# A change to a kernel

A Trainium2 kernel in Tile for eight cores. Each change is traced through the code before it is run; then its result is given, and at the end why.

## The inputs

From the reference program:

~~~python
kernel_name = 'mk_pixart_seq_d1_seqx_r2_87c654'
~~~

The reference program's inputs, by name, type and shape, before any split over the cores:

~~~text
x: bfloat16 [16, 224, 512]
cond_1024: bfloat16 [16, 512]
ctx_1024: bfloat16 [16, 750, 512]
L0_xcond_W_mod: bfloat16 [512, 3072]
L0_xcond_b_mod: bfloat16 [3072]
L0_xcond_W_qkv: bfloat16 [512, 1536]
L0_xcond_b_qkv: bfloat16 [1536]
L0_xcond_W_proj: bfloat16 [512, 512]
L0_xcond_b_proj: bfloat16 [512]
L0_xcond_W_qc: bfloat16 [512, 512]
L0_xcond_b_qc: bfloat16 [512]
L0_xcond_W_kvc: bfloat16 [512, 1024]
L0_xcond_b_kvc: bfloat16 [1024]
L0_xcond_W_cproj: bfloat16 [512, 512]
L0_xcond_b_cproj: bfloat16 [512]
L0_xcond_W_mlp1: bfloat16 [512, 2048]
L0_xcond_b_mlp1: bfloat16 [2048]
L0_xcond_W_mlp2: bfloat16 [2048, 512]
L0_xcond_b_mlp2: bfloat16 [512]
~~~

## The kernel

This version passes the check below.

~~~python
import concourse.bass as bass
import concourse.tile as tile
from concourse import mybir
from concourse.masks import make_identity
from concourse.replica_groups import get_cc_xor_peer_info
BF = mybir.dt.bfloat16
F32 = mybir.dt.float32
AF = mybir.ActivationFunctionType
OP = mybir.AluOpType
PRE = "L0_xcond_"
R8 = ("core_a", "core_b", "hbm")
GROUPS = [list(range(8))]
N = 224
S = 750
KT = 125
HD = 32
SC = HD ** -0.5
def input_shard_spec():
    return {
        "x": (R8, None, None),
        "ctx_1024": (R8, None, None),
        PRE + "W_mod": (None, R8),
        PRE + "b_mod": (R8,),
    }
def kernel(tc, ins, outs):
    nc = tc.nc
    out = outs[0]
    w = {k[len(PRE):]: v for k, v in ins.items() if k.startswith(PRE)}
    x_in, c_in, ctx_in = ins["x"], ins["cond_1024"], ins["ctx_1024"]
    V, A, G, T = nc.vector, nc.scalar, nc.gpsimd, nc.tensor
    ET = mybir.EngineType
    with tc.tile_pool(name="per", bufs=1) as P, \
            tc.tile_pool(name="ov", bufs=1) as OV, \
            tc.tile_pool(name="wk", bufs=2) as K, \
            tc.tile_pool(name="pt", bufs=1) as PTP, \
            tc.psum_pool(name="psS", bufs=2) as psS, \
            tc.psum_pool(name="psO", bufs=1) as psO, \
            tc.psum_pool(name="psD", bufs=3) as psD:
        gated = []
        def load(dst, src, gate=True):
            i = nc.sync.dma_start(out=dst, in_=src)
            if gate:
                gated.append(i)
        c16 = OV.tile([16, 512], BF, name="c16", offset=49152)
        load(c16[:], c_in[:, :], False)
        Wmod = OV.tile([128, 4, 384], BF, name="Wmod", offset=49152 + 1024)
        load(Wmod[:], w["W_mod"][:, :].rearrange("(kc p) n -> p kc n", p=128), False)
        rows = P.tile([32, 128], BF, name="rows")
        rmod = P.tile([3, 128], BF, name="rmod")
        r128 = lambda ap: ap.rearrange("(r p) -> r p", p=128)
        A.dma_start(out=rmod[:], in_=r128(w["b_mod"][:]))
        A.dma_start(out=rows[0:4, :], in_=r128(w["b_qkv"][0:512]))
        A.dma_start(out=rows[4:8, :], in_=r128(w["b_qkv"][1024:1536]))
        A.dma_start(out=rows[8:12, :], in_=r128(w["b_qc"][:]))
        A.dma_start(out=rows[12:16, :], in_=r128(w["b_kvc"][512:1024]))
        A.dma_start(out=rows[16:32, :], in_=r128(w["b_mlp1"][:]))
        ctx_sb = [[OV.tile([KT, 3, 512], BF, name=f"ctx{b}{h}", offset=6144 * b + 3072 * h) for h in range(2)] for b in range(2)]
        def load_ctx(b, h, gate):
            load(ctx_sb[b][h][:], ctx_in[b, :, :].rearrange("(p t) d -> p t d", t=6)[:, 3 * h:3 * h + 3, :], gate)
        x_sb = [P.tile([128, 2, 512], BF, name=f"x_sb{b}") for b in range(2)]
        def load_x(b, gate):
            load(x_sb[b][:, 0, :], x_in[b, 0:128, :], gate)
            load(x_sb[b][:, 1, :], x_in[b, 96:224, :], gate)
        def wload(name, c0, c1, offset=None, gate=True):
            kin = w[name].shape[0] // 128
            if offset is None:
                t = P.tile([128, kin, c1 - c0], BF, name=f"w_{name}{c0}")
            else:
                t = OV.tile([128, kin, c1 - c0], BF, name=f"w_{name}{c0}", offset=offset)
            load(t[:], w[name][:, c0:c1].rearrange("(kc p) n -> p kc n", p=128), gate)
            return t
        load_ctx(0, 0, False)
        load_x(0, False)
        Wkc = wload("W_kvc", 0, 512, 24576, False)
        load_ctx(0, 1, False)
        Wqk = wload("W_qkv", 0, 1024, 32768)
        Wv = wload("W_qkv", 1024, 1536, 32768 + 8192)
        Wvc = wload("W_kvc", 512, 1024, 24576 + 4096)
        load_x(1, True)
        Wproj = wload("W_proj", 0, 512)
        brow = P.tile([128, 3, 512], BF, name="brow")
        for i, n in enumerate(("b_proj", "b_cproj", "b_mlp2")):
            load(brow[:, i, :], w[n][:].partition_broadcast(128))
        Wqc = wload("W_qc", 0, 512)
        load_ctx(1, 0, True)
        load_ctx(1, 1, True)
        Wcproj = wload("W_cproj", 0, 512)
        Wm1 = wload("W_mlp1", 0, 2048)
        Wm2 = wload("W_mlp2", 0, 512)
        ident = P.tile([128, 128], BF, name="ident")
        make_identity(nc, ident[:])
        mhalf = P.tile([128, 4], F32, name="mhalf")
        V.memset(mhalf[:], -0.5)
        ones = P.tile([128, 1], BF, name="ones")
        V.memset(ones[:], 1.0)
        flag = P.tile([1, 1], mybir.dt.int32, name="flag")
        rdall = P.tile([128, 16, 8], F32, name="rdall")
        tasks, avail = [], {}
        def add(name, cost, needs, fn, lat=0, **eng):
            tasks.append((name, cost, needs, fn, lat, eng))
        zeros = []
        def zero(name, needs, fn, lat=0, **eng):
            zeros.append((name, 0, needs, fn, lat, eng))
        clk = {"pe": 0, "act": 0, "dve": 0, "pool": 0, "open": 0}
        def run_tasks():
            todo = zeros + tasks
            zeros.clear()
            tasks.clear()
            while todo:
                best = None
                for i, (name, cost, needs, fn, lat, eng) in enumerate(todo):
                    if any(n not in avail for n in needs) or lat < 0 and name[-1] == "_" and clk["open"] > 1:
                        continue
                    t = max([avail[n] for n in needs], default=0)
                    if best is None or t < best[0]:
                        best = (t, i)
                    if t <= clk["pe"] + (250 if name[0] == "A" else 0):
                        best = (t, i)
                        break
                assert best is not None, [x[0] for x in todo][:5]
                name, cost, needs, fn, lat, eng = todo.pop(best[1])
                clk["pe"] = max(clk["pe"], best[0]) + cost
                fn()
                if name[-1] == "_" and name[:3] != "pp1":
                    clk["open"] += 1
                if name + "_" in avail and name[:3] != "pp1":
                    clk["open"] -= 1
                if name == "m2000" or name == "m2010":
                    clk["open"] += 1
                if name == "m2007" or name == "m2017":
                    clk["open"] -= 1
                end = clk["pe"]
                for e in ("dve", "act", "pool"):
                    if eng.get(e):
                        clk[e] = max(clk[e], clk["pe"] + 150) + eng[e]
                        end = max(end, clk[e] + 150)
                if "chain" in eng:
                    e, c = eng["chain"]
                    clk[e] = max(clk[e], end) + c
                    end = clk[e] + 150
                avail.setdefault(name, end + lat)
        def rstd_nmr(mv, n, np_, part=0, made=None):
            if part == 2:
                V.scalar_tensor_tensor(out=made[1][:np_], in0=mv[:np_, :, 0], scalar=-1.0, in1=made[0][:np_], op0=OP.mult, op1=OP.mult)
                return made
            ve = K.tile([128, n], F32, name="ve", tag=f"ve{n}", bufs=4)
            rs = K.tile([128, n], F32, name="rs", tag=f"rs{n}", bufs=6)
            nm = K.tile([128, n], F32, name="nm", tag=f"nm{n}", bufs=6)
            V.tensor_scalar(out=ve[:np_], in0=mv[:np_, :, 1], scalar1=1e-6, scalar2=None, op0=OP.add)
            G.tensor_tensor(out=rs[:np_], in0=ve[:np_], in1=mhalf[:np_, :n], op=OP.pow)
            if part == 1:
                return rs, nm
            V.scalar_tensor_tensor(out=nm[:np_], in0=mv[:np_, :, 0], scalar=-1.0, in1=rs[:np_], op0=OP.mult, op1=OP.mult)
            return rs, nm
        def stats(src, mv, i, np_):
            st = K.tile([128, 6], F32, name="st", tag="st", bufs=6)
            V.bn_stats(st[:np_], src)
            V.bn_aggr(mv[:np_, i, :], st[:np_])
        lns = {}
        def ln_a(key, srcs):
            n = len(srcs)
            mv = K.tile([128, n, 2], F32, name="mv", tag=f"mv{n}", bufs=4)
            sts = [K.tile([128, 6], F32, name="st", tag="st", bufs=6) for _ in srcs]
            for i, src in enumerate(srcs):
                V.bn_stats(sts[i][:], src)
            for i in range(n):
                V.bn_aggr(mv[:, i, :], sts[i][:])
            lns[key] = (mv, srcs, rstd_nmr(mv, n, 128, 1))
        def ln_b(key):
            mv, srcs, made = lns.pop(key)
            n = len(srcs)
            rs = made[0]
            res = []
            for i, src in enumerate(srcs):
                xn = K.tile([128, 512], BF, name="xn", tag="xn", bufs=4)
                V.tensor_scalar(out=xn[:], in0=src, scalar1=mv[:, i, 0:1], scalar2=rs[:, i:i + 1], op0=OP.subtract, op1=OP.mult)
                res.append(xn)
            return res
        pTs = {}
        LO = (0, 96)
        WD = (96, 128)
        def transp_tile(xn, t, key):
            if t == 0:
                pTs[key] = psD.tile([128, 4, N], BF, name="pT", tag="d")
            for kc in range(4):
                T.transpose(pTs[key][:, kc, LO[t]:LO[t] + WD[t]], xn[:, kc * 128:(kc + 1) * 128], ident[:, 0:WD[t]])
            return pTs[key]
        st_ = {}
        def mod_a():
            pt = psD.tile([128, 4, 16], BF, name="pst", tag="d")
            for kc in range(4):
                T.transpose(pt[:, kc, :], c16[:, kc * 128:(kc + 1) * 128], ident[:16, :16])
            st_["c"] = [K.tile([128, 6], F32, name="st", tag="st", bufs=6) for _ in range(3)]
            V.bn_stats(st_["c"][0][:KT], ctx_sb[0][0][:, 0, :])
            th = K.tile([128, 4, 16], F32, name="th", tag="th", bufs=1)
            A.activation(th[:], pt[:], AF.Tanh, scale=0.5)
            sT = P.tile([128, 4, 16], BF, name="sT")
            V.scalar_tensor_tensor(out=sT[:], in0=th[:], scalar=1.0, in1=pt[:], op0=OP.add, op1=OP.mult)
            st_["sT"] = sT
        vecT = P.tile([128, 32], F32, name="vecT")
        bq, bv, bqc, bvc, bm1 = (vecT[:, a:b] for a, b in ((0, 4), (4, 8), (8, 12), (12, 16), (16, 32)))
        mod_src = P.tile([128, 8, 3, 2], F32, name="mod_src")
        modT = P.tile([128, 8, 6], F32, name="modT")
        modS = P.tile([128, 24, 2], F32, name="modS")
        modB = P.tile([128, 24, 2], BF, name="modB")
        vecB = P.tile([128, 32], BF, name="vecB")
        bm1h = P.tile([128, 16], F32, name="bm1h")
        sc1 = P.tile([128, 2, 4, 2], F32, name="sc1")
        def mod_v():
            pv = psD.tile([128, 32], BF, name="psv", tag="d")
            T.transpose(pv[:], rows[:], ident[:32, :32])
            V.tensor_copy(vecT[:], pv[:])
            A.copy(vecB[:], pv[:])
            V.tensor_scalar(out=bm1h[:], in0=vecT[:, 16:32], scalar1=0.5, scalar2=None, op0=OP.mult)
        def mod_b():
            pm = psD.tile([128, 3, 16], F32, name="psm", tag="d")
            pb = psD.tile([128, 4], BF, name="psb", tag="d")
            T.transpose(pb[:, 0:3], rmod[:], ident[:3, :3])
            bmod = K.tile([128, 3], F32, name="bmod", tag="bmod", bufs=1)
            V.tensor_copy(bmod[:], pb[:, 0:3])
            V.bn_stats(st_["c"][1][:KT], ctx_sb[0][0][:, 1, :])
            for m in range(3):
                for kc in range(4):
                    T.matmul(pm[:, m, :], lhsT=Wmod[:, kc, m * 128:(m + 1) * 128], rhs=st_["sT"][:, kc, :], start=kc == 0, stop=kc == 3)
            for m in range(3):
                li = V.tensor_scalar(out=mod_src[:, :, m, :], in0=pm[:, m, :].rearrange("p (d b) -> p d b", b=2),
                                     scalar1=0.5, scalar2=bmod[:, m:m + 1], op0=OP.mult, op1=OP.add)
            V.bn_stats(st_["c"][2][:KT], ctx_sb[0][0][:, 2, :])
            st_["mvc"] = K.tile([128, 3, 2], F32, name="mvc", tag="mvc", bufs=4)
            for j in range(3):
                V.bn_aggr(st_["mvc"][:KT, j, :], st_["c"][j][:KT])
            for g_ in gated:
                tc.add_manual_dep(g_.ins, li.ins.name, mybir.DependencyInfo(mybir.DependencyClass.Sync, mybir.DependencyReason.DATA), reason="the exchange goes first")
            with tc.collective(replica_groups=GROUPS, shared_outs=[modT[:]], sems=1) as cc:
                inc = cc.remote_dma_broadcast_einops(modT[:], mod_src[:].rearrange("p d m b -> p d (m b)"),
                                                     remote_sem=cc.sems[0], rearrange="R P S F -> S P R F")
                cc.wait_inc(cc.sems[0], inc, acquire=[modT[:]])
        def mod_c():
            V.tensor_copy(modS[:], modT[:].rearrange("p r (m b) -> p (r m) b", b=2))
            V.tensor_scalar(out=sc1[:, 0], in0=modS[:, 4:8, :], scalar1=1.0, scalar2=None, op0=OP.add)
            V.tensor_scalar(out=sc1[:, 1], in0=modS[:, 16:20, :], scalar1=1.0, scalar2=None, op0=OP.add)
            G.tensor_copy(modB[:], modS[:])
        def modulate(pT, dst, b, si, shift0, act):
            for kc in range(4):
                if kc in act:
                    A.activation(dst[:, kc, :], pT[:, kc, :], AF.Identity, bias=modS[:, shift0 + kc, b:b + 1], scale=sc1[:, si, kc, b:b + 1])
                else:
                    V.tensor_scalar(out=dst[:, kc, :], in0=pT[:, kc, :], scalar1=sc1[:, si, kc, b:b + 1],
                                    scalar2=modS[:, shift0 + kc, b:b + 1], op0=OP.mult, op1=OP.add)
        x1 = [[P.tile([128, 512], F32, name=f"x1{b}{t}") for t in range(2)] for b in range(2)]
        gate_a = [P.tile([128, 512], BF, name=f"ga{b}") for b in range(2)]
        gate_m = [P.tile([128, 512], BF, name=f"gm{b}") for b in range(2)]
        Wpg = [P.tile([128, 4, 512], BF, name=f"Wpg{b}") for b in range(2)]
        bp = P.tile([128, 2, 512], F32, name="bp")
        gbm = [P.tile([128, 512], F32, name=f"gbm{b}") for b in range(2)]
        def row_bcast(cols, dst):
            pg = psD.tile([128, 512], F32, name="pg", tag="d")
            for kc in range(4):
                T.matmul(pg[:, kc * 128:(kc + 1) * 128], lhsT=cols[:, kc:kc + 1].broadcast_to([128, 128]), rhs=ident[:], start=True, stop=True)
            A.copy(dst, pg[:])
        def vproj(bvcol, W, i):
            pb = psD.tile([128, 512], F32, name="pb", tag="d")
            for kc in range(4):
                T.matmul(pb[:], lhsT=bvcol[:, kc:kc + 1].broadcast_to([128, 128]), rhs=W[:, kc, :], start=kc == 0, stop=kc == 3)
            V.tensor_tensor(out=bp[:, i, :], in0=pb[:], in1=brow[:, i, :], op=OP.add)
        def gate_task(b):
            V.tensor_tensor(out=Wpg[b][:], in0=Wproj[:], in1=gate_a[b][:].unsqueeze(1).broadcast_to([128, 4, 512]), op=OP.mult)
        def x1_init(b):
            gb = gbm[b]
            G.tensor_tensor(out=gb[:], in0=gate_a[b][:], in1=bp[:, 0, :], op=OP.mult)
            for t in range(2):
                G.tensor_tensor(out=x1[b][t][:], in0=x_sb[b][:, t, :], in1=gb[:], op=OP.add)
        ctxT = [OV.tile([128, 4, S], BF, name=f"ctxT{b}", offset=12288 + 6016 * b) for b in range(2)]
        kcT = [P.tile([128, 4, S], BF, name=f"kcT{b}") for b in range(2)]
        vc = [P.tile([KT, 6, 16, 33], BF, name=f"vc{b}") for b in range(2)]
        cns = {}
        def ctx_stats(b, h):
            mv = K.tile([128, 3, 2], F32, name="mvc", tag="mvc", bufs=4)
            sts = [K.tile([128, 6], F32, name="st", tag="st", bufs=6) for _ in range(3)]
            for j in range(3):
                V.bn_stats(sts[j][:KT], ctx_sb[b][h][:, j, :])
            for j in range(3):
                V.bn_aggr(mv[:KT, j, :], sts[j][:KT])
            return mv
        def ctx_apply(b, h, rn):
            rs, nm = rn
            for j in range(3):
                t = h * 3 + j
                cn = K.tile([128, 512], BF, name="cn", tag="cn", bufs=6)
                if b == 0 and j == 1:
                    A.activation(cn[:KT], ctx_sb[b][h][:, j, :], AF.Identity, bias=nm[:KT, j:j + 1], scale=rs[:KT, j:j + 1])
                else:
                    e = V if (b, j) in ((0, 0), (1, 2)) else G
                    e.tensor_scalar(out=cn[:KT], in0=ctx_sb[b][h][:, j, :], scalar1=rs[:KT, j:j + 1], scalar2=nm[:KT, j:j + 1], op0=OP.mult, op1=OP.add)
                cns[b, t] = cn
        def ctx_norm(b):
            for h in range(2):
                ctx_apply(b, h, rstd_nmr(ctx_stats(b, h), 3, KT))
        def ctx_T(b, t):
            pT = psD.tile([128, 4, 128], BF, name="pcT", tag="d")
            for kc in range(4):
                T.transpose(pT[:, kc, 0:KT], cns[b, t][:KT, kc * 128:(kc + 1) * 128], ident[:KT, :KT])
            (A.copy if t % 2 == 0 else V.tensor_copy)(ctxT[b][:, :, t * KT:(t + 1) * KT], pT[:, :, 0:KT])
        part = {}
        def ctx_k(b, m, hf, half):
            if half != 1:
                part["k", b, m, hf] = psD.tile([128, 375], F32, name="pk", tag="d")
            pk = part["k", b, m, hf]
            for kc in ((0, 1), (2, 3), (0, 1, 2, 3))[half]:
                T.matmul(pk[:], lhsT=Wkc[:, kc, m * 128:(m + 1) * 128], rhs=ctxT[b][:, kc, hf * 375:(hf + 1) * 375], start=kc == 0, stop=kc == 3)
            if half:
                A.copy(kcT[b][:, m, hf * 375:(hf + 1) * 375], pk[:])
        def ctx_v(b, t, half):
            if half == 0:
                part["v", b, t] = psD.tile([KT, 512], F32, name="pvv", tag="d")
            pv_ = part["v", b, t]
            for kc in (2 * half, 2 * half + 1):
                T.matmul(pv_[:], lhsT=ctxT[b][:, kc, t * KT:(t + 1) * KT], rhs=Wvc[:, kc, :], start=kc == 0, stop=kc == 3)
            if half:
                (A.copy if b == 0 or t % 2 else V.tensor_copy)(vc[b][:, t, :, 0:32], pv_[:].rearrange("p (h d) -> p h d", d=32))
        hT = [OV.tile([128, 4, N], BF, name=f"hT{b}", offset=45056 + 1792 * b) for b in range(2)]
        qT = [P.tile([128, 4, N], BF, name=f"qT{b}") for b in range(2)]
        kT = [P.tile([128, 4, N], BF, name=f"kT{b}") for b in range(2)]
        v1 = [P.tile([112, 2, 16, 33], BF, name=f"v1{b}") for b in range(2)]
        xns = {}
        def x_T(b, t):
            pT = transp_tile(xns[b, t], t, ("x", b))
            if t == 1:
                modulate(pT, hT[b], b, 0, 0, ())
        def proj_T(dst, W, col0, src, bias, mp):
            pq = psD.tile([128, 2, N], F32, name="pq", tag="d")
            for j in range(2):
                c0 = col0 + (mp * 2 + j) * 128
                for kc in range(4):
                    T.matmul(pq[:, j, :], lhsT=W[:, kc, c0:c0 + 128], rhs=src[:, kc, :], start=kc == 0, stop=kc == 3)
            if bias is None:
                A.copy(dst[:, mp * 2:mp * 2 + 2, :], pq[:])
            else:
                V.tensor_tensor(out=dst[:, mp * 2:mp * 2 + 2, :], in0=pq[:],
                                in1=bias[:, mp * 2:mp * 2 + 2].unsqueeze(2).broadcast_to([128, 2, N]), op=OP.add)
        def self_v(b, t):
            pv_ = psD.tile([112, 512], F32, name="pv1", tag="d")
            for kc in range(4):
                T.matmul(pv_[:], lhsT=hT[b][:, kc, t * 112:(t + 1) * 112], rhs=Wv[:, kc, :], start=kc == 0, stop=kc == 3)
            A.copy(v1[b][:, t, :, 0:32], pv_[:].rearrange("p (h d) -> p h d", d=32))
        qcT = [P.tile([128, 4, N], BF, name=f"qcT{b}") for b in range(2)]
        operands = {("s", b): (qT[b], kT[b], v1[b], 112, 2) for b in range(2)}
        operands.update({("c", b): (qcT[b], kcT[b], vc[b], KT, 6) for b in range(2)})
        ats, pos = {}, {}
        def normalise(po, at, g, rd):
            V.reciprocal(rd.rearrange("p (t h) -> p t h", h=4), po[:, :, :, 32])
            V.tensor_tensor(out=at[:, :, g * 128:(g + 1) * 128].rearrange("p t (h d) -> p t h d", d=32), in0=po[:, :, :, 0:32],
                            in1=rd.rearrange("p (t h) -> p t h", h=4).unsqueeze(3).broadcast_to([128, 2, 4, 32]), op=OP.mult)
        def at_tile(kind, b):
            ats[kind, b] = K.tile([128, 2, 512], BF, name="at", tag="at")
            return ats[kind, b]
        def scores(kind, b, g, r, hps=(0, 1)):
            q, k, vv, kt, nkt = operands[kind, b]
            sp = {hp: psS.tile([128, 2, 512], F32, name="sp", tag="sp") for hp in hps}
            for c in range(2):
                for hp in hps:
                    for h in (2 * hp, 2 * hp + 1):
                        T.matmul(sp[hp][:kt, h % 2, c * N:(c + 1) * N],
                                 lhsT=k[h * 32:(h + 1) * 32, g, (2 * r + c) * kt:(2 * r + c + 1) * kt],
                                 rhs=q[h * 32:(h + 1) * 32, g, :], start=True, stop=True)
            pts = {}
            for hp in hps:
                PT = PTP.tile([128, 2, 2 * N], BF, name="PT", tag="PT", bufs=4)
                A.activation(PT[:kt], sp[hp][:kt, :, 0:2 * N], AF.Exp, scale=SC)
                pts[hp] = PT
            return pts
        def values(kind, b, g, r, pts, hps=(0, 1)):
            q, k, vv, kt, nkt = operands[kind, b]
            first = r == 0 and hps[0] == 0
            if first:
                pos[0] = psO.tile([128, 2, 4, 33], F32, name="po", tag="po")
                if g == 0:
                    at_tile(kind, b)
            po = pos[0]
            for hp in hps:
                for h in (2 * hp, 2 * hp + 1):
                    for c in range(2):
                        for t in range(2):
                            T.matmul(po[:, t, h, :], lhsT=pts[hp][:kt, h % 2, c * N + t * 96:c * N + t * 96 + 128],
                                     rhs=vv[:, 2 * r + c, g * 4 + h, :], start=first,
                                     stop=(r == nkt // 2 - 1 and c == 1), skip_group_check=True)
                            first = False
            if r == nkt // 2 - 1 and hps[-1] == 1:
                normalise(po, ats[kind, b], g, rdall[:, (4 if kind == "c" else 0) + b * 8 + g, :])
                clk["dve"] = max(clk["dve"], clk["pe"] + 200) + 520
                avail[f"at{kind}{b}{g}"] = clk["dve"] + 150
        def range_count():
            rd = rdall[:].rearrange("p a b -> p (a b)")
            lo = K.tile([128, 128], BF, name="lo", tag="lo", bufs=1)
            ok = K.tile([128, 128], BF, name="ok", tag="ok", bufs=1)
            cnt = K.tile([128, 1], F32, name="cnt", tag="cnt", bufs=1)
            cb = K.tile([128, 1], BF, name="cb", tag="cb", bufs=1)
            V.tensor_scalar(out=lo[:], in0=rd, scalar1=1e-30, scalar2=None, op0=OP.is_ge)
            V.scalar_tensor_tensor(out=ok[:], in0=rd, scalar=1e20, in1=lo[:], op0=OP.is_le, op1=OP.mult)
            V.tensor_reduce(out=cnt[:], in_=ok[:], op=OP.add, axis=mybir.AxisListType.X)
            V.tensor_copy(cb[:], cnt[:])
            cbs[0] = cb
        cbs = {}
        def range_check():
            cb = cbs[0]
            pf = psD.tile([1, 1], F32, name="pf", tag="d")
            T.matmul(pf[:], lhsT=cb[:], rhs=ones[:], start=True, stop=True)
            V.tensor_scalar(out=flag[:], in0=pf[:], scalar1=-1.0, scalar2=16384.0, op0=OP.mult, op1=OP.add)
        def safe_attention(kind, b):
            q, k, vv, kt, nkt = operands[kind, b]
            at = at_tile(kind, b)
            nb = 1 if kind == "s" else 2
            w = kt * nkt // nb
            for g in range(4):
                po = psO.tile([128, 2, 4, 33], F32, name="po", tag="po")
                first = True
                for h in range(4):
                    for t in range(2):
                        sp = psS.tile([128, 2, 512], F32, name="sps", tag="sp")
                        for j in range(nb):
                            T.matmul(sp[:, j, 0:w], lhsT=q[h * 32:(h + 1) * 32, g, t * 96:t * 96 + 128],
                                     rhs=k[h * 32:(h + 1) * 32, g, j * w:(j + 1) * w], start=True, stop=True)
                        mx = K.tile([128, 1], F32, name="mx", tag="mx")
                        V.tensor_reduce(out=mx[:], in_=sp[:, 0:nb, 0:w], op=OP.max, axis=mybir.AxisListType.XY)
                        V.tensor_scalar(out=mx[:], in0=mx[:], scalar1=-SC, scalar2=None, op0=OP.mult)
                        pr = OV.tile([128, 750], BF, name="pr", offset=4096)
                        A.activation(pr[:, 0:kt * nkt].rearrange("p (j c) -> p j c", j=nb), sp[:, 0:nb, 0:w], AF.Exp, bias=mx[:, 0:1], scale=SC)
                        pt = psD.tile([128, 6, 128], BF, name="ptr", tag="d")
                        for c in range(nkt):
                            T.transpose(pt[:kt, c, :], pr[:, c * kt:(c + 1) * kt], ident[:])
                        PT = PTP.tile([128, 6, 128], BF, name="PTs", tag="PT", bufs=4)
                        V.tensor_copy(PT[:kt, 0:nkt, :], pt[:kt, 0:nkt, :])
                        for c in range(nkt):
                            T.matmul(po[:, t, h, :], lhsT=PT[:kt, c, :], rhs=vv[:, c, g * 4 + h, :], start=first, stop=c == nkt - 1, skip_group_check=True)
                            first = False
                normalise(po, at, g, rdall[:, g, :])
        def recompute():
            for b in range(2):
                x1_init(b)
                G.tensor_tensor(out=gbm[b][:], in0=gate_m[b][:], in1=brow[:, 2, :], op=OP.mult)
                safe_attention("s", b)
                for g in range(4):
                    at_T("s", b, g)
                for t in range(2):
                    mid_proj(b, t, 0)
                    mid_proj(b, t, 1)
                    mid_norm(b, t)
                    mid_add(b, t)
                    mid_T(b, t)
                for mp in range(2):
                    proj_T(qcT[b], Wqc, 0, qns[b], bqc, mp)
                safe_attention("c", b)
                for g in range(4):
                    at_T("c", b, g)
                for t in range(2):
                    post_proj(b, t, 0)
                    post_proj(b, t, 1)
                    post_norm(b, t)
                    post_add(b, t)
                    post_T(b, t)
                for mp in range(8):
                    mlp1(b, mp)
                    if b == 0:
                        cubic0(mp)
                        gelu0(mp)
            for t in range(2):
                for q in range(8):
                    mlp2(t, q)
                mlp_out(t)
        def add_attention(kind, b, after):
            rounds = operands[kind, b][4] // 2
            hold = {}
            n = rounds * 4
            for i in range(n + 1):
                g, r = divmod(i, rounds)
                needs = list(after) if i == 0 else []
                if i < n:
                    needs += [f"q{kind}{b}{g // 2}"] + ([f"ks{b}{g // 2}"] if kind == "s" else [f"kc{b}{g}", f"kc{b}{g}a"])
                if i:
                    needs += [f"E{kind}{b}{i - 1}"]
                    rp = (i - 1) % rounds
                    needs += [f"v{kind}{b}{2 * rp}", f"v{kind}{b}{2 * rp + 1}"]
                def fn(i=i, g=g, r=r, hps=(0, 1)):
                    if i < n:
                        hold.setdefault(i, {}).update(scores(kind, b, g, r, hps))
                        for hp in hps:
                            clk["act"] = max(clk["act"], clk["pe"] - 200 * len(hps) * (i > 0) + 150) + 800
                            avail[f"E{kind}{b}{i}" + "x" * (hp == 0)] = clk["act"] + 100
                    if i:
                        gp, rp = divmod(i - 1, rounds)
                        values(kind, b, gp, rp, hold[i - 1], hps)
                name = f"A{kind}{b}{i}"
                if (kind, b) == ("c", 1) and i >= 5:
                    half = 250 * (i < n) + 230
                    add(name + "x", half, [x if x != f"E{kind}{b}{i - 1}" else x + "x" for x in needs], lambda fn=fn: fn(hps=(0,)))
                    add(name, half, needs + [name + "x"], lambda fn=fn: fn(hps=(1,)))
                else:
                    add(name, 450 * (i < n) + 400 * (i > 0), needs, fn, 0)
            return [f"A{kind}{b}{n}"]
        aTs, qns = {}, {}
        def at_T(kind, b, g):
            if g == 0:
                aTs[kind, b] = K.tile([128, 4, N], BF, name="aT", tag="aT")
            pT = psD.tile([128, N], BF, name="paT", tag="d")
            at = ats[kind, b]
            for t in range(2):
                T.transpose(pT[:, LO[t]:LO[t] + WD[t]], at[:, t, g * 128:(g + 1) * 128], ident[:, 0:WD[t]])
            V.tensor_copy(aTs[kind, b][:, g, :], pT[:])
        def out_proj(key, aT, W, dst, t, half):
            if half == 0:
                part[key] = psD.tile([128, 512], F32, name="pp", tag="d") if key[:2] != ("p", 1) else psS.tile([128, 2, 512], F32, name="pps", tag="sp")[:, 0]
            pp = part[key]
            for kc in ((0, 1, 2), (3,))[half]:
                T.matmul(pp[:, :], lhsT=aT[:, kc, t * 96:t * 96 + 128], rhs=W[:, kc, :], start=kc == 0, stop=kc == 3)
            if half:
                V.tensor_tensor(out=dst[:], in0=pp[:, :], in1=dst[:], op=OP.add)
        def mid_proj(b, t, half):
            out_proj(("m", b, t), aTs["s", b], Wpg[b], x1[b][t], t, half)
            if half:
                ln_a(("m", b, t), [x1[b][t][:]])
        def mid_norm(b, t):
            xns["m", b, t], = ln_b(("m", b, t))
        def mid_add(b, t):
            G.tensor_tensor(out=x1[b][t][:], in0=x1[b][t][:], in1=bp[:, 1, :], op=OP.add)
        def mid_T(b, t):
            pT = transp_tile(xns["m", b, t], t, ("m", b))
            if t == 1:
                qns[b] = K.tile([128, 4, N], BF, name="qn", tag="qn")
                V.tensor_copy(qns[b][:], pT[:])
        h2T = [P.tile([128, 4, N], BF, name=f"h2T{b}") for b in range(2)]
        hid = [OV.tile([128, 16, N], BF, name=f"hid{b}", offset=32768 + 7168 * b) for b in range(2)]
        def gatem_task(b):
            row_bcast(modB[:, 20:24, b], gate_m[b][:])
            G.tensor_tensor(out=gbm[b][:], in0=gate_m[b][:], in1=brow[:, 2, :], op=OP.mult)
        def post_proj(b, t, half):
            out_proj(("p", b, t), aTs["c", b], Wcproj, x1[b][t], t, half)
            if half:
                ln_a(("p", b, t), [x1[b][t][:]])
        def post_norm(b, t):
            xns["p", b, t], = ln_b(("p", b, t))
        def post_add(b, t):
            G.tensor_tensor(out=x1[b][t][:], in0=x1[b][t][:], in1=gbm[b][:], op=OP.add)
        def post_T(b, t):
            pT = transp_tile(xns["p", b, t], t, ("p", b))
            if t == 1:
                modulate(pT, h2T[b], b, 1, 12, ())
        def mlp1(b, mp):
            if b:
                ph = psS.tile([128, 2, 512], F32, name="ph", tag="sp")[:, 0]
            else:
                ph = psD.tile([128, 512], F32, name="ph0", tag="d")
            for j in range(2):
                m = mp * 2 + j
                for kc in range(4):
                    T.matmul(ph[:, j * N:(j + 1) * N], lhsT=Wm1[:, kc, m * 128:(m + 1) * 128], rhs=h2T[b][:, kc, :], start=kc == 0, stop=kc == 3)
            if b:
                for j in range(2):
                    m = mp * 2 + j
                    A.activation(hid[b][:, m, :], ph[:, j * N:(j + 1) * N], AF.Gelu_apprx_tanh, bias=bm1[:, m:m + 1])
                return
            xh = OV.tile([128, 2, N], F32, name="xh", offset=1792 * (mp % 4))
            u = OV.tile([128, 2, N], F32, name="u", offset=1792 * (4 + mp % 2))
            V.scalar_tensor_tensor(out=xh[:], in0=ph[:, 0:2 * N].rearrange("p (j n) -> p j n", j=2), scalar=0.5,
                                   in1=bm1h[:, mp * 2:mp * 2 + 2].unsqueeze(2).broadcast_to([128, 2, N]), op0=OP.mult, op1=OP.add)
            G.tensor_tensor(out=u[:], in0=xh[:], in1=xh[:], op=OP.mult)
            xus[mp] = xh, u
        xus = {}
        def cubic0(mp):
            xh, u = xus[mp]
            V.scalar_tensor_tensor(out=u[:], in0=u[:], scalar=0.25 / 0.044715, in1=xh[:], op0=OP.add, op1=OP.mult)
        def gelu0(mp):
            xh, u = xus.pop(mp)
            A.activation(u[:], u[:], AF.Tanh, scale=8 * 0.044715 * 0.7978845608028654)
            V.scalar_tensor_tensor(out=hid[0][:, 2 * mp:2 * mp + 2, :], in0=u[:], scalar=1.0, in1=xh[:], op0=OP.add, op1=OP.mult)
        PIECES = ((0, 0, 0, 512), (0, 1, 0, 512), (1, 0, 0, 256), (1, 0, 256, 256), (1, 1, 0, 256), (1, 1, 256, 256))
        ys = [OV.tile([128, cw], BF, name=f"ys{i}", offset=49152 + 2048 * b + 1024 * t + 2 * c0) for i, (b, t, c0, cw) in enumerate(PIECES)]
        pys = {}
        def mlp2(i, q):
            b, t, c0, cw = PIECES[i]
            if q == 0:
                pys[i] = psD.tile([128, cw], F32, name="py", tag="d")
            for kc in range(q * 2, q * 2 + 2):
                T.matmul(pys[i][:], lhsT=hid[b][:, kc, t * 96:t * 96 + 128], rhs=Wm2[:, kc, c0:c0 + cw], start=kc == 0, stop=kc == 15)
        def mlp_out(i):
            b, t, c0, cw = PIECES[i]
            yt = OV.tile([128, cw], F32, name=f"yt{i}", offset=47104 + 4 * c0)
            V.tensor_tensor(out=yt[:], in0=pys[i][:], in1=gate_m[b][:, c0:c0 + cw], op=OP.mult)
            V.tensor_tensor(out=ys[i][:], in0=yt[:], in1=x1[b][t][:, c0:c0 + cw], op=OP.add)
        avail.update(mod=10500, L_wkc=7500, L_wqk=12000, L_wv=13600, L_wvc=15200, L_x1=16000, L_wp=17600, L_br=18800, L_wqc=20400,
                     L_ctx1=22700, L_wcp=24300, L_wm=37000, xn0=10000)
        def add_mid(b):
            for g in range(4):
                add(f"aTs{b}{g}", 140, [f"ats{b}{g}"], lambda g=g: at_T("s", b, g), dve=200)
            for t in range(2):
                add(f"mp{b}{t}_", 790, [f"aTs{b}{g}" for g in range(4)] + [f"wpg{b}"], lambda t=t: mid_proj(b, t, 0), -10**6)
            for t in range(2):
                add(f"mp{b}{t}", 265, [f"aTs{b}3", f"mp{b}{t}_", f"x1i{b}", "bp1"], lambda t=t: mid_proj(b, t, 1), 200, dve=1550, chain=("pool", 505))
                zero(f"mn{b}{t}", [f"mp{b}{t}"], lambda t=t: mid_norm(b, t), dve=520)
                zero(f"mx{b}{t}", [f"mn{b}{t}"], lambda t=t: mid_add(b, t), pool=1107)
            for t in range(2):
                add(f"mT{b}{t}", 270, [f"mn{b}{t}"] + [f"mT{b}0"] * t, lambda t=t: mid_T(b, t), dve=480 * t)
            for mp in range(2):
                add(f"qc{b}{mp}", 920, [f"mT{b}0", f"mT{b}1", "L_wqc"], lambda mp=mp: proj_T(qcT[b], Wqc, 0, qns[b], bqc, mp), dve=535)
        def add_post(b):
            for g in range(4):
                add(f"aTc{b}{g}", 140, [f"atc{b}{g}"], lambda g=g: at_T("c", b, g), dve=200)
            for t in range(2):
                add(f"pp{b}{t}_", 790, [f"aTc{b}{g}" for g in range(4 - b)] + ["Ac112"] * b + [f"gm{b}", "L_wcp"], lambda t=t: post_proj(b, t, 0), -10**6)
            for t in range(2):
                add(f"pp{b}{t}", 265, [f"aTc{b}3", f"pp{b}{t}_"], lambda t=t: post_proj(b, t, 1), 200, dve=1550, chain=("pool", 505))
                zero(f"pn{b}{t}", [f"pp{b}{t}"], lambda t=t: post_norm(b, t), dve=520)
                zero(f"px{b}{t}", [f"pn{b}{t}"], lambda t=t: post_add(b, t), pool=1107)
            for t in range(2):
                add(f"pT{b}{t}", 270, [f"pn{b}{t}"] + [f"pT{b}0"] * t, lambda t=t: post_T(b, t), dve=1220 * t)
        def add_qkv(b):
            for t in range(2 * b):
                add(f"xT{b}{t}", 270, ["xn0" if b == 0 else "x_norm1", "mod"] + [f"xT{b}0"] * t, lambda t=t: x_T(b, t), dve=1220 * t)
            h = [f"xT{b}0", f"xT{b}1"]
            for mp in range(2):
                add(f"qs{b}{mp}", 920, h + ["L_wqk"], lambda mp=mp: proj_T(qT[b], Wqk, 0, hT[b], bq, mp), dve=535)
                add(f"ks{b}{mp}", 920, h + ["L_wqk"], lambda mp=mp: proj_T(kT[b], Wqk, 512, hT[b], None, mp), act=430)
                if mp == 0:
                    for t in range(2):
                        add(f"vs{b}{t}", 1050, h + ["L_wv"], lambda t=t: self_v(b, t), act=500)
        def add_ctx_T(b):
            for t in range(6):
                add(f"cT{b}{t}", 270, ["cn00" if b == 0 else f"cn1{t // 3}"], lambda t=t: ctx_T(b, t), **({"act": 468} if t % 2 == 0 else {"dve": 325}))
        def add_k(b, ms, hfs):
            for m in ms:
                for hf in hfs:
                    nm = f"kc{b}{m}" if hf else f"kc{b}{m}a"
                    add(nm + "_", 385, [f"cT{b}{t}" for t in range(3 * hf, 3 * hf + 3)] + ["L_wkc"], lambda m=m, hf=hf: ctx_k(b, m, hf, 0), -10**6)
                    add(nm, 385, [nm + "_"], lambda m=m, hf=hf: ctx_k(b, m, hf, 1), act=370)
        def add_v(b):
            for t in range(6):
                add(f"vc{b}{t}_", 525, [f"cT{b}{t}", "L_wvc"], lambda t=t: ctx_v(b, t, 0), -10**6)
                add(f"vc{b}{t}", 525, [f"vc{b}{t}_"], lambda t=t: ctx_v(b, t, 1), **({"act": 500} if b == 0 or t % 2 else {"dve": 600}))
        with tc.manual_schedule(engines={ET.PE, ET.Activation, ET.DVE, ET.Pool}):
            mod_a()
            mod_b()
            for b in range(2):
                G.memset(v1[b][:, :, :, 32:33], 1.0)
                G.memset(vc[b][:, :, :, 32:33], 1.0)
            rnc = rstd_nmr(st_["mvc"], 3, KT, 1)
            mvx = K.tile([128, 2, 2], F32, name="mvx", tag="mvx", bufs=1)
            stx = [K.tile([128, 6], F32, name="st", tag="st", bufs=6) for _ in range(2)]
            V.bn_stats(stx[0][:], x_sb[0][:, 0, :])
            rstd_nmr(st_["mvc"], 3, KT, 2, rnc)
            ctx_apply(0, 0, rnc)
            V.bn_stats(stx[1][:], x_sb[0][:, 1, :])
            for t in range(2):
                V.bn_aggr(mvx[:, t, :], stx[t][:])
            rnx = rstd_nmr(mvx, 2, 128, 1)
            mod_c()
            for t in range(2):
                ctx_T(0, t)
            for t in range(2):
                xn = K.tile([128, 512], BF, name="xn", tag="xn", bufs=4)
                V.tensor_scalar(out=xn[:], in0=x_sb[0][:, t, :], scalar1=mvx[:, t, 0:1], scalar2=rnx[0][:, t:t + 1], op0=OP.subtract, op1=OP.mult)
                xns[0, t] = xn
            ctx_T(0, 2)
            ctx_k(0, 0, 0, 2)
            for t in range(2):
                x_T(0, t)
            clk["pe"] = 12000
            avail["xT00"] = avail["xT01"] = 12500
            mvc1 = ctx_stats(0, 1)
            rnc1 = rstd_nmr(mvc1, 3, KT, 1)
            ctx_k(0, 1, 0, 2)
            avail["cs00"] = 17300
            zero("cn00", ["cs00"], lambda: ctx_apply(0, 1, rstd_nmr(mvc1, 3, KT, 2, rnc1)), 100, dve=400, act=707, pool=741)
            for m in range(2):
                avail[f"kc0{m}a"] = 12000
        with tc.manual_schedule(engines={ET.PE, ET.Activation}):
            after = []
            for kind, b in (("s", 0), ("s", 1), ("c", 0), ("c", 1)):
                after = add_attention(kind, b, after)
            for kind, b in (("s", 0), ("s", 1), ("c", 0), ("c", 1)):
                (add_mid if kind == "s" else add_post)(b)
            for t in range(3):
                avail[f"cT0{t}"] = 12000
            add("vec", 60, [], mod_v, dve=100)
            add_qkv(0)
            add("ga0", 300, ["mod", "L_wp"], lambda: row_bcast(modB[:, 8:12, 0], gate_a[0][:]), act=500)
            add("bp0", 1050, ["L_wp", "L_br"], lambda: vproj(vecB[:, 4:8], Wproj, 0), dve=602)
            add_qkv(1)
            add("ga1", 300, ["mod", "L_wp"], lambda: row_bcast(modB[:, 8:12, 1], gate_a[1][:]), act=500)
            add("bp1", 1050, ["L_wcp", "L_br"], lambda: vproj(vecB[:, 12:16], Wcproj, 1), dve=602)
            add_k(0, range(2, 4), (0,))
            for t in range(3, 6):
                add(f"cT0{t}", 270, ["cn00"], lambda t=t: ctx_T(0, t), **({"act": 468} if t % 2 == 0 else {"dve": 325}))
            for b in range(2):
                zero(f"wpg{b}", [f"ga{b}", "L_wp"], lambda b=b: gate_task(b), dve=1135)
            zero("x_stat1", ["L_x1"], lambda: ln_a(("x", 1), [x_sb[1][:, t, :] for t in range(2)]), 100, dve=1500, chain=("pool", 664))
            def xn1():
                xns[1, 0], xns[1, 1] = ln_b(("x", 1))
            zero("x_norm1", ["x_stat1"], xn1, dve=750)
            for b in range(2):
                zero(f"x1i{b}", ["bp0", f"ga{b}"], lambda b=b: x1_init(b), pool=3320)
            cst = {}
            def cs(h):
                mv = ctx_stats(1, h)
                cst[h] = mv, rstd_nmr(mv, 3, KT, 1)
            def cn(h):
                mv, made = cst[h]
                ctx_apply(1, h, rstd_nmr(mv, 3, KT, 2, made))
            zero("cs10", ["L_ctx1"] + ["As14"], lambda: cs(0), 100, dve=2230, chain=("pool", 824))
            zero("cn10", ["cs10"], lambda: cn(0), dve=400, pool=1500)
            zero("cs11", ["cn10"] + ["As14"], lambda: cs(1), 100, dve=2230, chain=("pool", 824))
            zero("cn11", ["cs11"], lambda: cn(1), dve=400, pool=1500)
            add("gm0", 300, ["mod", "L_br", "x1i0", "Ac00"], lambda: gatem_task(0), act=500, pool=1107)
            add("gm1", 300, ["mod", "L_br", "x1i1", "Ac00"], lambda: gatem_task(1), act=500, pool=1107)
            add_k(0, range(2), (1,))
            add_v(0)
            add_k(0, range(2, 4), (1,))
            add_ctx_T(1)
            add_k(1, range(1), (0, 1))
            add_v(1)
            add_k(1, range(1, 4), (0, 1))
            zero("chk0", ["Ac112", "pT11"], range_count, dve=600)
            add("chk", 30, ["chk0"], range_check, dve=100)
            for mp in range(8):
                add(f"m10{mp}", 920, ["pT00", "pT01", "L_wm"], lambda mp=mp: mlp1(0, mp), 100, dve=600, chain=("pool", 1100))
                zero(f"h0{mp}c", [f"m10{mp}"], lambda mp=mp: cubic0(mp), 100, dve=600)
                zero(f"h0{mp}", [f"h0{mp}c"], lambda mp=mp: gelu0(mp), 100, act=500, chain=("dve", 600))
            for t in range(2):
                for q in range(8):
                    add(f"m20{t}{q}", 525, [f"h0{q}"] + [f"m20{t}{q - 1}"] * (q > 0) + ["Ac112"] * t, lambda t=t, q=q: mlp2(t, q), -10**6)
                zero(f"y0{t}", [f"m20{t}7", "pT11"], lambda t=t: mlp_out(t), dve=1200)
            for mp in range(8):
                add(f"m11{mp}", 920, ["pT10", "pT11", "Ac112"], lambda mp=mp: mlp1(1, mp), act=670 + (1300 if mp == 0 else 0))
            run_tasks()
        def finish():
            with tc.manual_schedule(engines={ET.PE, ET.Activation}):
                every = OV.tile([128, 16384], BF, name="every", offset=0)
                for i in (2, 3, 4, 5):
                    for q in range(8):
                        mlp2(i, q)
                    mlp_out(i)
            parts = [every[:, (2 * b + t) * 4096 + 8 * c0:(2 * b + t) * 4096 + 8 * (c0 + cw)].rearrange("p (r c) -> p r c", r=8)
                     for b, t, c0, cw in PIECES]
            oview = out[:, :, :].rearrange("(r b) n d -> b n r d", b=2)
            with tc.collective(replica_groups=GROUPS, shared_outs=[every[:]], sems=6) as cc:
                for arm in tc.SwitchCoreId([ET.Pool, ET.SP]):
                    r = arm.logical % 8
                    if r:
                        p = get_cc_xor_peer_info(arm.logical, r, node_id_4=arm.node_id_4)
                        for i, (b, t, c0, cw) in enumerate(PIECES):
                            cc.remote_dma(parts[i][32 * t:, r, :], ys[i][32 * t:, :], remote_sem=cc.sems[i], pid=p.peer_pid,
                                          routing_id=p.peer_routing_id, dma_engine_mask=p.peer_dma_mask)
                    else:
                        cc.wait_entry_barrier(synchronizes=[every[:]])
                        n = 0
                        for s in range(1, 8):
                            p = get_cc_xor_peer_info(arm.logical + s, s, node_id_4=arm.node_id_4)
                            n += bin(p.peer_dma_mask).count("1")
                        for i, (b, t, c0, cw) in enumerate(PIECES):
                            rows_ = slice(0, 128) if t == 0 else slice(128, 224)
                            nc.sync.dma_start(out=oview[b, rows_, 0, c0:c0 + cw], in_=ys[i][32 * t:, :])
                            cc.wait_inc(cc.sems[i], n, acquire=[parts[i]])
                            nc.sync.dma_start(out=oview[b, rows_, 1:8, c0:c0 + cw], in_=parts[i][32 * t:, 1:8, :])
        bad = nc.values_load(flag[0:1, 0:1], min_val=0, max_val=16384)
        with tc.If(bad < 1, preferred_fallthrough_block=True) as safe:
            finish()
        with safe.Else():
            recompute()
            finish()
~~~

## The check

Each version is built for the chip and then run in the instruction-level simulator with its race detector on. The run must end, and the outputs must be finite and agree with the reference within bounds. A version can fail by a data race, a semaphore race, a deadlock, NaN or inf, wrong values, a read of memory that it has not written, or a refusal by the build. The simulator fills memory that was never written with NaN and refuses most reads of bytes that still belong to an earlier tile. Tile gives a tile its slot at its first write; tiles of one tag take their slots in the order in which the code first writes them, while other ready work may be reordered; a deadlock over slots is found when the kernel is built.

## Change 1, to the kernel above

~~~diff
--- before.py
+++ after.py
@@ -671,7 +671,7 @@
             zero("cn00", ["cs00"], lambda: ctx_apply(0, 1, rstd_nmr(mvc1, 3, KT, 2, rnc1)), 100, dve=400, act=707, pool=741)
             for m in range(2):
                 avail[f"kc0{m}a"] = 12000
-        with tc.manual_schedule(engines={ET.PE, ET.Activation}):
+        with tc.manual_schedule(engines={ET.PE, ET.Activation, ET.DVE}):
             after = []
             for kind, b in (("s", 0), ("s", 1), ("c", 0), ("c", 1)):
                 after = add_attention(kind, b, after)
~~~

### Trace

1. The diff has one hunk. It adds `ET.DVE` to the engine set of the second `tc.manual_schedule`, the block that ends with `run_tasks()`. No operand, shape, bank, tag, offset or collective changes. VectorE instructions emitted in that block now keep code order. PE and Activation already kept it. Pool is still free in that block.

2. Name and operand: `ET.DVE` appears in the first block's set, `{ET.PE, ET.Activation, ET.DVE, ET.Pool}`, so the name exists. No instruction is added, so operand legality and space do not move.

3. Values and races: can fixed order change the data? The emitted instructions and their code-order dependencies are unchanged; Tile derives its semaphores from them. The Trainium skill's VectorE page says a same-engine read-after-write is not safe by program order alone. Here no hand-written VectorE wait is removed, and `ln_a`, `cubic0` and the others stay Tile-tracked. This closes.

4. Deadlock is the real question. It can come from a VectorE write that waits for a slot whose last reader comes later on VectorE, or behind a PE or ACT instruction waiting on later VectorE work. Free order could hide that; fixed order cannot. Each tag's liveness in emitted order must therefore be checked.

5. Short-lived tags: in the changed block `st` (6) is written and read inside `ln_a` or `ctx_stats`. `mvc` (4) has exactly four tiles: `st_["mvc"]`, `mvc1`, `cs(0)`, `cs(1)`. `mv1`, `rs1` and `ve1` are consumed by `ln_b` or the Pool `pow` long before the fifth or seventh tile. This closes.

6. `xn` (4): two tiles from block one, two from `xn1`, then mid 0, mid 1, post 0, post 1. Post 0 reuses mid 0's slots; `mT00` and `mT01` must precede `qc0*`, hence `Ac0*`, hence `pn0*`. `at` and `aT` (2) follow s0, s1, c0, c1; c0 needs `qc0`, which needs all of s0's transposes and projections. This closes.

7. `cn` (6): `cn11` reuses the slots of batch 0 tiles 3 to 5, read by `cT03`..`cT05`. Could `cn11` be emitted first? It waits for `As14`, `cn10` and `cs11`, each adding modelled microseconds, while `cT03` needs only `cn00`, available near 18 to 19 µs. A PE filler whose ready time has come is picked in list order, and the smallest ready time decides only when no task is ready; with `cT03` available so much earlier, the transposes should likely come first.

8. PSUM: `po` (1) is reopened only after `normalise` has been emitted by the same `values`. `psD` readers on VectorE are emitted in the function of the last matmul or transpose, except that of `py`, which is in `mlp_out`. PE order and the number of open `d` tiles are unchanged, so a VectorE reader waits only for work emitted earlier. This closes, provided step 9 holds.

9. Fixed offsets: `xh` uses `offset=1792 * (mp % 4)`, so `mlp1(0, 4)` overwrites the bytes last read by `gelu0(0)`. If `m104` is emitted before `h00`, VectorE would hold the new `xh` ahead of the read that frees it, a deadlock. In the model, `m100` ends, then VectorE takes about 150+600+150, Pool 1100+150 and `lat` 100: about 2250 ns. `cubic0` adds about 1000, so `h00` is eligible near 3250 ns. Four back-to-back `m10` tasks at 920 ns would put `m104`'s start only 2760 ns after `m100`'s end, which would be too early.

10. That spacing does not look reachable. `m100` needs `pT00` and `pT01`, so it runs during `Ac1*`, listed first in `tasks`. Each round costs ACT 2×800 ns and PE about 850 ns, leaving room for roughly one 920 ns filler. Spacing is near 1770 ns, putting `m104` about 6200 ns after `m100` ends. VectorE load is about 2040 ns per spacing, so backlog grows by a few hundred ns per trip, through two queued stages; perhaps 4500 ns for the middle trip, still below 6200. At `m107` against `h03` the margin is of the same kind. Zeros head `todo`, so an eligible `h0*` goes out first.

11. `u` alternates on `mp % 2`, but its first writer is Pool, which is free; `cubic0(2)` follows `m102`'s chain and so follows `gelu0(0)`. `yt` is written and read within `mlp_out`; `hid` overlays weights used much earlier. `xh` and `u` over `ctx_sb` come after `cn11`, which precedes the whole of `Ac1`.

12. `recompute` and `finish` lie outside the changed block. Forecast: a pass. The riskiest item is the `xh` reuse, closed by the order from `zero(f"h0{mp}", ...)` and the `Ac1` rounds. The remaining risk is a build-time slot deadlock, since the task timeline is estimated by hand.

Verdict before the run: it passes the check (chance of passing: 77 in 100).

### Result

The version deadlocked.

~~~text
concourse.bass_interp.DeadlockException: Deadlock detected!
Tile u_2084 (needed by I-2086, InstTensorTensor from kernel.py::565) is waiting for a slot of tag 'offset=7168 bytes=1792 bufs=1 align_bytes=32' of pool 'ov' (bufs=1); all of that tag's slots are held by u_1992.
Tile u_2132 (needed by I-2134, InstTensorTensor from kernel.py::565) is waiting for a slot of tag 'offset=8960 bytes=1792 bufs=1 align_bytes=32' of pool 'ov' (bufs=1); all of that tag's slots are held by u_2038.
Tile xh_2163 (needed by I-2165, InstTensorScalarPtr from kernel.py::563) is waiting for a slot of tag 'offset=3584 bytes=1792 bufs=1 align_bytes=32' of pool 'ov' (bufs=1); all of that tag's slots are held by xh_1991.
Tile py_2198 (needed by I-2199, InstMatmult from kernel.py::583) is waiting for a slot of tag 'd' of pool 'psD' (bufs=3); all of that tag's slots are held by paT_2181, ph0_2154, ph0_2185.
If the tiles on a line above must be live at the same time, raise bufs= for their tag or give some of them another tag.
If tiles on the same bytes must be live at the same time, give one of them other bytes, for example with offset= or a larger ring window.
Core 0, ins I-2166, InstTensorTensor from kernel.py::565 deadlocked waiting for instruction I-2165, InstTensorScalarPtr from kernel.py::563 to complete in instruction I-2166
Core 0, ins I-2166, InstTensorTensor from kernel.py::565 deadlocked waiting for instruction I-2086, InstTensorTensor from kernel.py::565 to start in instruction I-2166
Core 0, ins I-2168, InstTensorScalarPtr from kernel.py::574 deadlocked waiting for instruction I-2165, InstTensorScalarPtr from kernel.py::563 to start in instruction I-2168
Core 0, ins I-2169, InstTensorScalarPtr from kernel.py::570 deadlocked waiting for instruction I-2086, InstTensorTensor from kernel.py::565 to complete in instruction I-2169
[cut]
~~~

## Trying a fix

Step 9 names this fault: `xh_2163` at `offset=3584` is `m106`'s, `xh_1991` is `m102`'s, and `gelu0(2)` (I-2168, line 574) stands behind I-2165. Eight `xh` ranges remove the reuse without moving `psD` order; `cubic0` also needs `gelu0(mp - 2)` first, for `u`.

~~~diff
--- before.py
+++ after.py
@@ -559,6 +559,6 @@
                     A.activation(hid[b][:, m, :], ph[:, j * N:(j + 1) * N], AF.Gelu_apprx_tanh, bias=bm1[:, m:m + 1])
                 return
-            xh = OV.tile([128, 2, N], F32, name="xh", offset=1792 * (mp % 4))
-            u = OV.tile([128, 2, N], F32, name="u", offset=1792 * (4 + mp % 2))
+            xh = OV.tile([128, 2, N], F32, name="xh", offset=1792 * mp)
+            u = OV.tile([128, 2, N], F32, name="u", offset=1792 * (8 + mp % 2))
             V.scalar_tensor_tensor(out=xh[:], in0=ph[:, 0:2 * N].rearrange("p (j n) -> p j n", j=2), scalar=0.5,
                                    in1=bm1h[:, mp * 2:mp * 2 + 2].unsqueeze(2).broadcast_to([128, 2, N]), op0=OP.mult, op1=OP.add)
@@ -722,5 +722,5 @@
             for mp in range(8):
                 add(f"m10{mp}", 920, ["pT00", "pT01", "L_wm"], lambda mp=mp: mlp1(0, mp), 100, dve=600, chain=("pool", 1100))
-                zero(f"h0{mp}c", [f"m10{mp}"], lambda mp=mp: cubic0(mp), 100, dve=600)
+                zero(f"h0{mp}c", [f"m10{mp}"] + ([f"h0{mp - 2}"] if mp > 1 else []), lambda mp=mp: cubic0(mp), 100, dve=600)
                 zero(f"h0{mp}", [f"h0{mp}c"], lambda mp=mp: gelu0(mp), 100, act=500, chain=("dve", 600))
             for t in range(2):
~~~

Each `xh` has its own bytes, so no VectorE first write waits for a later `gelu0`. The tiles end at 17920, below `ctxT1` at 18304; `ctxT0` has served its readers before `pT00`. The `u` need orders `gelu0(mp - 2)` before `cubic0(mp)` and makes no task cycle. A later VectorE order fault, hidden until now, or a shifted modelled time remains the risk, a modest one. Chance of passing: 83 in 100.

The patched version passed the check.

The run confirms that the build now finishes and the check passes; the patched version was not run on a chip. The patch cures the fault and keeps `ET.DVE`. It gives up reuse: `xh` and `u` now end at byte 17920 instead of 10752. The added need on `h0{mp}c` was not run alone, so it is not proven necessary. The trip number of I-2168 is not printed, but it follows from the message: `u_1992` and `u_2038` hold the `u` bytes, so `gelu0(0)` and `gelu0(1)` are done, while `xh_1991` is still held and the `gelu0` instruction I-2168 waits for I-2165 to start. The `cn` slots of step 7 still rest on modelled times.

## Why change 1 failed

The rule that decides the case comes from the code and the build's message: where a slot's last reader and its next first writer are on one engine with fixed order, the reader must be emitted first. Here the `xh` write of `m106` was emitted before `gelu0(2)`. The same holds for an instruction on that engine that waits for the new write through another engine, as `cubic0(mp)` waits for Pool's write of `u`.

Before the change, VectorE was free. The engine set does not enter `clk`, so `run_tasks()` emitted the same order, but VectorE could run a ready `gelu0` ahead of the write that waited for its bytes.

On a chip. The build stops while the instructions are being ordered, so no program exists and nothing reaches a chip.

The trace in hindsight. Step 10 failed. Step 9 had found the right buffer and the right reversal, but step 10 closed it with "perhaps 4500 ns for the middle trip, still below 6200" and "the margin is of the same kind" for `m107` against `h03`. No trip was tabulated, and the pair that failed, `m106` against `h02`, was never tested.

The 1770 ns spacing and the start of the backlog were assumed. Step 10's "PE about 850 ns" is also wrong from `i >= 5` on: there `add_attention` splits each `Ac1` round into two tasks of 250 + 230 = 480 ns (230 in the last round), and a filler can be picked between the two. Step 10's own load of 2040 against 1770 says that the model's `clk["dve"]` falls behind by 270 ns per trip, and that lag delays both `cubic0` and `gelu0`. `clk`, the costs and the `needs` are all printed, so running `run_tasks()` by hand would have given the emission order.

Step 11's "and so follows" has no ground. In the failing version nothing in `needs` ties a later `m10` or `h0{mp}c` to an earlier `gelu0`; the order rests on modelled time alone. The patched version removes the reuse of `xh` and ties `h0{mp}c` to `h0{mp - 2}`. Step 8's pass was conditional on step 9 and falls with it. Step 12 repeats the closure of step 10 and is wrong with it.

To carry over. When an engine is added to a fixed-order schedule, check every reused slot whose last reader is on that engine: the reader must be emitted before the slot's next first writer if that writer is on the engine too, and before any instruction on the engine that waits for that write through other engines. Where only a cost model separates them, tabulate every trip instead of estimating a margin.
